# Moving the shared PSUM bank's hand-offs to other slots of the attention step on the tensor, scalar and vector engines

A Trainium2 kernel in raw Bass, reviewed for correctness before it was run.

## The reference

~~~python
import numpy as np
import jax
import jax.numpy as jnp
def _softmax(x, axis=-1):
    return jax.nn.softmax(x, axis=axis)
def _gelu(x):
    return jax.nn.gelu(x, approximate=True)
def _silu(x):
    return jax.nn.silu(x)
def _sigmoid(x):
    return jax.nn.sigmoid(x)
def _layernorm(x, axis=-1, eps=1e-05):
    m = jnp.mean(x, axis=axis, keepdims=True)
    v = jnp.var(x, axis=axis, keepdims=True)
    return (x - m) / jnp.sqrt(v + eps)
def _scatter_add(tgt, idx, src, axis=0):
    return tgt.at[idx].add(src)
def _segment_sum(src, seg, n):
    return jax.ops.segment_sum(src, seg, n)
kernel_name = 'mk_macaron_d1_jaxref_r8_83ef56'
def setup_inputs(seed: int=0):
    np.random.seed(seed)
    _w = jnp.asarray
    def _L0_attn_setup():
        import jax, jax.numpy as jnp
        import numpy as np
        LN_EPS = 1e-05
        NUM_HEAD = 16
        key = jax.random.key(seed)
        ks = jax.random.split(key, 10)
        B, S, E = (2, 256, 128)
        sc = 0.02
        return {'x': jax.random.normal(ks[0], (B, S, E), jnp.float32), 'wq': jax.random.normal(ks[1], (E, E), jnp.float32) * sc, 'bq': jax.random.normal(ks[2], (E,), jnp.float32) * sc, 'wk': jax.random.normal(ks[3], (E, E), jnp.float32) * sc, 'bk': jax.random.normal(ks[4], (E,), jnp.float32) * sc, 'wv': jax.random.normal(ks[5], (E, E), jnp.float32) * sc, 'bv': jax.random.normal(ks[6], (E,), jnp.float32) * sc, 'wo': jax.random.normal(ks[7], (E, E), jnp.float32) * sc, 'bo': jax.random.normal(ks[8], (E,), jnp.float32) * sc, 'gamma': jnp.ones((E,), jnp.float32), 'beta': jnp.zeros((E,), jnp.float32)}
    _L0_attn_in = _L0_attn_setup()
    def _L0_ffn_setup():
        import jax, jax.numpy as jnp
        import numpy as np
        B, S, D = (1, 256, 128)
        E, K, F = (64, 8, 96)
        SF = 96
        C = 64
        ROUTED_SCALE = 1.0
        def _moe_forward(x, router_w, w_gate, w_up, w_down, ws_gate_up, ws_down):
            T = x.shape[0]
            logits = x.astype(jnp.float32) @ router_w.T
            probs = jax.nn.softmax(logits, axis=-1)
            topk_w, topk_ids = jax.lax.top_k(probs, K)
            topk_w = topk_w / jnp.sum(topk_w, axis=-1, keepdims=True)
            topk_w = topk_w.astype(x.dtype)
            N = T * K
            flat_e = topk_ids.reshape(-1)
            flat_w = topk_w.reshape(-1)
            tok = jnp.arange(N) // K
            onehot = flat_e[:, None] == jnp.arange(E)[None, :]
            pos = jnp.cumsum(onehot, axis=0)[jnp.arange(N), flat_e] - 1
            valid = pos < C
            idx = jnp.where(valid, flat_e * C + pos, E * C)
            x_buf = jnp.zeros((E * C + 1, x.shape[1]), x.dtype).at[idx].set(x[tok])
            xb = x_buf[:E * C].reshape(E, C, -1)
            g = jnp.einsum('ecd,edf->ecf', xb, w_gate)
            u = jnp.einsum('ecd,edf->ecf', xb, w_up)
            h = jax.nn.silu(g) * u
            y = jnp.einsum('ecf,efd->ecd', h, w_down).reshape(E * C, -1)
            safe = jnp.where(valid, idx, 0)
            contrib = y[safe] * (flat_w * valid.astype(flat_w.dtype))[:, None]
            routed = jax.ops.segment_sum(contrib, tok, num_segments=T)
            routed = routed * ROUTED_SCALE
            gu = x @ ws_gate_up
            sg, su = (gu[:, :SF], gu[:, SF:])
            shared = jax.nn.silu(sg) * su @ ws_down
            return routed + shared
        key = jax.random.key(seed)
        ks = jax.random.split(key, 7)
        w = 0.02
        return {'hidden_states': jax.random.normal(ks[0], (B, S, D), jnp.float32), 'router_w': jax.random.normal(ks[1], (E, D), jnp.float32) * w, 'w_gate': jax.random.normal(ks[2], (E, D, F), jnp.float32) * w, 'w_up': jax.random.normal(ks[3], (E, D, F), jnp.float32) * w, 'w_down': jax.random.normal(ks[4], (E, F, D), jnp.float32) * w, 'ws_gate_up': jax.random.normal(ks[5], (D, 2 * SF), jnp.float32) * w, 'ws_down': jax.random.normal(ks[6], (SF, D), jnp.float32) * w}
    _L0_ffn_in = _L0_ffn_setup()
    _d = {'L0_attn_x': _L0_attn_in['x'], 'L0_attn_wq': _L0_attn_in['wq'], 'L0_attn_bq': _L0_attn_in['bq'], 'L0_attn_wk': _L0_attn_in['wk'], 'L0_attn_bk': _L0_attn_in['bk'], 'L0_attn_wv': _L0_attn_in['wv'], 'L0_attn_bv': _L0_attn_in['bv'], 'L0_attn_wo': _L0_attn_in['wo'], 'L0_attn_bo': _L0_attn_in['bo'], 'L0_attn_gamma': _L0_attn_in['gamma'], 'L0_attn_beta': _L0_attn_in['beta'], 'L0_ffn_router_w': _L0_ffn_in['router_w'], 'L0_ffn_w_gate': _L0_ffn_in['w_gate'], 'L0_ffn_w_up': _L0_ffn_in['w_up'], 'L0_ffn_w_down': _L0_ffn_in['w_down'], 'L0_ffn_ws_gate_up': _L0_ffn_in['ws_gate_up'], 'L0_ffn_ws_down': _L0_ffn_in['ws_down']}
    _x0 = _d['L0_attn_x']
    _d['L0_attn_x'] = jax.random.normal(jax.random.fold_in(jax.random.key(seed), 1), (8, 512, 128), dtype=_x0.dtype)
    del _x0
    return _d
def reference(L0_attn_x, L0_attn_wq, L0_attn_bq, L0_attn_wk, L0_attn_bk, L0_attn_wv, L0_attn_bv, L0_attn_wo, L0_attn_bo, L0_attn_gamma, L0_attn_beta, L0_ffn_router_w, L0_ffn_w_gate, L0_ffn_w_up, L0_ffn_w_down, L0_ffn_ws_gate_up, L0_ffn_ws_down):
    def _L0_attn_ref(x, wq, bq, wk, bk, wv, bv, wo, bo, gamma, beta):
        import jax, jax.numpy as jnp
        import numpy as np
        LN_EPS = 1e-05
        NUM_HEAD = 16
        B, S, E = x.shape
        H = NUM_HEAD
        D = E // H
        Q = x @ wq + bq
        K = x @ wk + bk
        V = x @ wv + bv
        Q = Q.reshape(B * H, S, D)
        K = K.reshape(B * H, S, D)
        V = V.reshape(B * H, S, D)
        scores = jnp.einsum('bqd,bkd->bqk', Q, K) / jnp.sqrt(jnp.float32(D))
        attn = jax.nn.softmax(scores, axis=-1)
        ctx = jnp.einsum('bqk,bkd->bqd', attn, V)
        ctx = ctx.reshape(B, S, E)
        out = ctx @ wo + bo
        out = out + x
        mu = jnp.mean(out, axis=-1, keepdims=True)
        var = jnp.var(out, axis=-1, keepdims=True)
        out = (out - mu) * jax.lax.rsqrt(var + LN_EPS) * gamma + beta
        return out
    def _L0_ffn_ref(hidden_states, router_w, w_gate, w_up, w_down, ws_gate_up, ws_down):
        import jax, jax.numpy as jnp
        import numpy as np
        B, S, D = (1, 256, 128)
        E, K, F = (64, 8, 96)
        SF = 96
        C = 64
        ROUTED_SCALE = 1.0
        def _moe_forward(x, router_w, w_gate, w_up, w_down, ws_gate_up, ws_down):
            T = x.shape[0]
            logits = x.astype(jnp.float32) @ router_w.T
            probs = jax.nn.softmax(logits, axis=-1)
            topk_w, topk_ids = jax.lax.top_k(probs, K)
            topk_w = topk_w / jnp.sum(topk_w, axis=-1, keepdims=True)
            topk_w = topk_w.astype(x.dtype)
            N = T * K
            flat_e = topk_ids.reshape(-1)
            flat_w = topk_w.reshape(-1)
            tok = jnp.arange(N) // K
            onehot = flat_e[:, None] == jnp.arange(E)[None, :]
            pos = jnp.cumsum(onehot, axis=0)[jnp.arange(N), flat_e] - 1
            valid = pos < C
            idx = jnp.where(valid, flat_e * C + pos, E * C)
            x_buf = jnp.zeros((E * C + 1, x.shape[1]), x.dtype).at[idx].set(x[tok])
            xb = x_buf[:E * C].reshape(E, C, -1)
            g = jnp.einsum('ecd,edf->ecf', xb, w_gate)
            u = jnp.einsum('ecd,edf->ecf', xb, w_up)
            h = jax.nn.silu(g) * u
            y = jnp.einsum('ecf,efd->ecd', h, w_down).reshape(E * C, -1)
            safe = jnp.where(valid, idx, 0)
            contrib = y[safe] * (flat_w * valid.astype(flat_w.dtype))[:, None]
            routed = jax.ops.segment_sum(contrib, tok, num_segments=T)
            routed = routed * ROUTED_SCALE
            gu = x @ ws_gate_up
            sg, su = (gu[:, :SF], gu[:, SF:])
            shared = jax.nn.silu(sg) * su @ ws_down
            return routed + shared
        b, s, d = hidden_states.shape
        x = hidden_states.reshape(-1, d)
        out = _moe_forward(x, router_w, w_gate, w_up, w_down, ws_gate_up, ws_down)
        return out.reshape(b, s, d)
    x = L0_attn_x
    x = x + 0.5 * _L0_ffn_ref(_layernorm(x, axis=-1), L0_ffn_router_w, L0_ffn_w_gate, L0_ffn_w_up, L0_ffn_w_down, L0_ffn_ws_gate_up, L0_ffn_ws_down)
    x = x + _L0_attn_ref(_layernorm(x, axis=-1), L0_attn_wq, L0_attn_bq, L0_attn_wk, L0_attn_bk, L0_attn_wv, L0_attn_bv, L0_attn_wo, L0_attn_bo, L0_attn_gamma, L0_attn_beta)
    x = x + 0.5 * _L0_ffn_ref(_layernorm(x, axis=-1), L0_ffn_router_w, L0_ffn_w_gate, L0_ffn_w_up, L0_ffn_w_down, L0_ffn_ws_gate_up, L0_ffn_ws_down)
    return x
_drawn_inputs = setup_inputs
def setup_inputs(seed=0):
    import zlib
    import numpy as np
    out = dict(_drawn_inputs(seed))
    spreads = {'L0_attn_gamma': (1.0, 0.2), 'L0_attn_beta': (0.0, 0.1)}
    factors = {'L0_attn_wq': 8.0,
     'L0_attn_bq': 8.0,
     'L0_attn_wk': 8.0,
     'L0_attn_bk': 8.0,
     'L0_attn_wv': 8.0,
     'L0_attn_bv': 8.0,
     'L0_attn_wo': 8.0,
     'L0_attn_bo': 5.335,
     'L0_ffn_router_w': 8.0,
     'L0_ffn_w_gate': 8.0,
     'L0_ffn_w_up': 8.0,
     'L0_ffn_w_down': 8.0,
     'L0_ffn_ws_gate_up': 8.0,
     'L0_ffn_ws_down': 8.0}
    for name, (base, spread) in spreads.items():
        noise = np.random.default_rng([zlib.crc32(name.encode()), seed]).standard_normal(out[name].shape)
        drawn = base * np.exp(spread * noise) if base else spread * noise
        out[name] = jnp.asarray(drawn.astype(out[name].dtype))
    for name, factor in factors.items():
        out[name] = (out[name] * factor).astype(out[name].dtype)
    return out
~~~

## The kernel before

This version passed the check below.

Parts that the change does not touch are left out, as marked.

~~~python
from contextlib import ExitStack
import concourse.bass as bass
from concourse import mybir
F32 = mybir.dt.float32
BF16 = mybir.dt.bfloat16
U32 = mybir.dt.uint32
ALU = mybir.AluOpType
ACT = mybir.ActivationFunctionType
X = mybir.AxisListType.X
P = 128
def macaron_kernel(nc, x_in, wq, bq, wk, bk, wv, bv, wo, bo, gamma, beta,
                   router_w, w_gate, w_up, w_down, ws_gate_up, ws_down, out):
    B, S, D = x_in.shape
    T = B * S
    NT = T // P
    E, _, F = w_gate.shape
    K8, C = 8, 64
    NP2 = E // 2
    GT = 4
    NG = NT // GT
    NACC = 4
    ACC = T + C
    XW = D + E
    H, HD = 16, 8
    HS = S // H
    NH = P // HS
    NPART = 3
    NR = NPART * NPART * HD
    MR = P - 2
    SCALE = float(HD) ** -0.5
    LN_EPS = 1e-5
    NBUF = 4
    NPB = 8
    AW = 19072
    assert 2 * NACC == NPB and NH * HS == P and C * 2 == P and T % (P * GT) == 0
    x_rows = x_in.rearrange("b s d -> (b s) d")
    out_rows = out.rearrange("b s d -> (b s) d")
    xw_dram = [nc.dram_tensor(f"dispatch_rows{p}", [T, XW], F32, kind="Internal").ap() for p in range(2)]
    parts_dram = nc.dram_tensor("qk_parts", [4, 2 * NPART, P, P], BF16, kind="Internal").ap()
    ctx_dram = nc.dram_tensor("ctx", [4, P, 512], F32, kind="Internal").ap()
    acc_dram = [nc.dram_tensor(f"routed_sums{p}", [NACC * ACC, D], F32, kind="Internal").ap() for p in range(2)]
    with ExitStack() as ctx:
        def sb(name, shape, dt=F32):
            return ctx.enter_context(nc.sbuf_tensor(name, shape, dt))
        def sem(name):
            return ctx.enter_context(nc.semaphore(name))
        def wait(eng, s, value):
            if isinstance(s, Event):
                s, value = s.sem, value + s.base
            if isinstance(value, int) and value <= 0:
                return
            eng.wait_ge(s, value)
# ... lines 53 to 108 left out
        KT = carve(NT * E)
# ... lines 110 to 117 left out
        NGB = 16
# ... lines 119 to 122 left out
        NYB = 4
        y_r = [carve(D) for _ in range(NYB)]
        shh = [carve(GT * P) for _ in range(2)]
        QC = H * P
# ... lines 127 to 162 left out
        psum = ctx.enter_context(nc.psum_tensor("psum", [P, 8 * 512], F32))
# ... lines 164 to 265 left out
        def _(sp):
# ... lines 267 to 336 left out
            def attention():
# ... lines 338 to 356 left out
                def ctx_load(t, r):
                    wait_each(sp, (a_use, use("o", t - 2) + 1 if not isinstance(t, int) or t >= 2 else 0),
                              (a_cst, 16 * t + 16))
                    for k, dst in enumerate((num_r, den2_r)):
# ... lines 361 to 369 left out
                max_rows(0, 0)
                def step(n, r, end=NT):
                    mid = not isinstance(n, int)
                    if mid or n + 3 < end:
                        stack_load(n + 3, (r + 3) % NBUF)
                    if mid or n + 1 < end:
                        max_rows(n + 1, (r + 1) % NBUF)
                    if mid or n >= 1:
                        ctx_store(n - 1, (r - 1) % NBUF)
                    if mid or n + 4 < end:
                        stack_store(n + 4, r)
                    if mid or n >= 1:
                        ctx_load(n - 1, (r - 1) % NBUF)
                for n in range(NBUF):
# ... lines 384 to 396 left out
        def _(pool):
# ... lines 398 to 412 left out
            def ffn(f):
# ... lines 414 to 436 left out
                def shared_add(g, r):
                    wait(pool, f.shh, g + 2 if not isinstance(g, int) or g + 2 < NG else NG)
                    wait(pool, f.shy, g + 1)
                    xs = x_sb[:, bass.ds(g * GT, GT), :]
# ... lines 441 to 460 left out
                LEAD = 12
# ... lines 462 to 498 left out
            def center(t, r):
                xt = x_sb[:, bass.ds(t, 1), :].rearrange("p a d -> p (a d)")
                wait(pool, a_rs, 1 if isinstance(t, int) else 0)
                wait(pool, a_use, use("x", t - 2) + 1 if not isinstance(t, int) or t >= 2 else 0)
                pool.tensor_tensor(xn_r[r % 2], xt, mv[:, bass.ds(t, 1), 0].to_broadcast([P, D]), ALU.subtract)\
                    .then_inc(a_xc, 1)
# ... lines 505 to 510 left out
            def split(t, r):
                p1, p2, p3 = [part_r[r % 2].rearrange("p (qk c t) -> p c qk t", qk=2, c=3)[:, c] for c in range(3)]
                qk, res = [b[r % 2].rearrange("p (qk t) -> p qk t", qk=2) for b in (qk_r, res_r)]
                waits = [(a_read, use("q", t) + 1)]
                if not isinstance(t, int) or t >= 2:
                    waits.append((a_pst, 16 * (t - 1)))
                wait_apart(pool, *waits)
# ... lines 518 to 543 left out
        def _(dve):
# ... lines 545 to 642 left out
                        wait(dve, f.sca[k % 2], 16 * ((k - NYB) // 2 + 1) if k >= NYB else 0)
                        for half in range(2):
                            rows = slice(half * C, (half + 1) * C)
                            col = D + 2 * k + half
                            dve.tensor_scalar(y_r[k % NYB][rows, :], bank[4 + r][rows, j * D:(j + 1) * D],
                                              gat[k % NGB][rows, col:col + 1], None, ALU.mult).then_inc(f.ys.sem, 1)
                def add(g, r):
                    xs = x_sb[:, bass.ds(g * GT, GT), :]
                    for a in range(NACC - 1):
                        if a == 0:
                            wait(dve, f.accl[r], 16 * NACC * ((g - r) // 2 + 1) if isinstance(g, int)
                                        else 8 * NACC * (g - r) + 16 * NACC)
                        else:
                            wait(dve, f.add, 2 * g + a)
                        if a == NACC - 2:
                            wait(dve, f.pair, g + 1)
                        src = acc_r[r * NACC + a].rearrange("p (i d) -> p i d", i=GT)
                        ins = dve.tensor_tensor(xs, xs, src, ALU.add)
                        ins.then_inc((f.add if a < NACC - 2 else f.acca).sem, 1)
                def next_stats(g):
                    wait(dve, f.acca, g + 1)
                    for j in range(GT):
                        dve.bn_stats(stats[:, bass.ds(g * GT + j, 1), :].rearrange("p a c -> p (a c)"),
                                     x_sb[:, bass.ds(g * GT + j, 1), :].rearrange("p a d -> p (a d)")).then_inc(a_stat, 1)
                if f.p == 1:
                    with dve.Fori(0, NG // 2) as i:
                        for r in range(2):
                            add(2 * i + r, r)
                    return
                for i in range(NBUF):
                    if i == 2:
                        wait(dve, f.sca[0], 16 * (NP2 // 2))
                        wait(dve, f.sca[1], 16 * (NP2 // 2))
                    ins = dve.memset(k_st[i][:, :], -1.0)
                ins.then_inc(s_kini, 1)
                dve.wait_ge(s_watt, 16 * 13)
                for i in range(2):
                    dve.tensor_copy(wqk_sb[:, i * D:(i + 1) * D].rearrange("k (d j) -> k d j", d=HD),
                                    wqk_raw[:, i * D:(i + 1) * D].rearrange("k (j d) -> k d j", d=HD)).then_inc(s_wqk, 1)
                for g in range(NG):
                    add(g, g % 2)
                    next_stats(g)
                    if g == 0:
                        variance(0, GT, a_stat, a_aggr, a_ve)
                    if g == 1:
                        inverse_std(0, GT, 1, a_sd, a_rs)
                    if g == 4:
                        dve.wait_ge(s_vini, 2)
                    if g in (4, 5, 6):
                        v_copy(g - 4, g - 4)
            def attention():
                variance(GT, NT, a_stat, a_aggr, a_ve)
                inverse_std(GT, NT, 2, a_sd, a_rs)
                def row_max(t, r, p):
                    dve.wait_ge(a_S, 8 * t + (p + 1))
                    src = psum[:, (p % 2) * 1024:(p % 2) * 1024 + 1024].rearrange("p (a k) -> p a k", a=2)
                    dve.tensor_reduce(mx_r[r % 2][:, 2 * p:2 * p + 2], src, X, ALU.max).then_inc(a_mx, 1)
                def max_high(t, r):
                    dve.wait_ge(a_mx, 8 * t + 8)
                    hl = mhl_r[r % 2].rearrange("p (g h q) -> p g h q", g=NH, h=2)
                    mx = mx_r[r % 2].rearrange("p (g q) -> p g q", g=NH)
                    dve.tensor_copy(hl[:, :, 0, :], mx).then_inc(a_hi, 1)
                def max_low(t, r):
                    dve.wait_ge(a_hi, t + 1)
                    hl = mhl_r[r % 2].rearrange("p (g h q) -> p g h q", g=NH, h=2)
                    mx = mx_r[r % 2].rearrange("p (g q) -> p g q", g=NH)
                    dve.tensor_tensor(hl[:, :, 1, :], mx, hl[:, :, 0, :], ALU.subtract).then_inc(a_hl, 1)
                def ctx_div(t, r):
                    dve.wait_ge(a_cd[r % 2], lap(t, r % 2, 2, 16 * 2))
                    dve.reciprocal(den2_r[r % 2], den2_r[r % 2]).then_inc(a_rc, 1)
                    dve.wait_ge(a_rc, t + 1)
                    wait(dve, a_use, use("o", t - 2) + 1 if not isinstance(t, int) or t >= 2 else 0)
                    dve.tensor_tensor(cT_r[r % 2], num_r[r % 2], den2_r[r % 2], ALU.mult).then_inc(a_ct, 1)
                def z_add(t):
                    dve.wait_ge(a_use, use("o", t) + 1)
                    dve.wait_ge(a_zb, t + 1)
                    z = z_sb[:, bass.ds(t * P, P)]
                    dve.tensor_tensor(z, bank[7][:, 0:P], z, ALU.add).then_inc(a_read, 1)
                def z_stats(t):
                    dve.wait_ge(a_read, use("o", t) + 1)
                    dve.bn_stats(statz[:, bass.ds(t, 1), :].rearrange("p a c -> p (a c)"),
                                 z_sb[:, bass.ds(t * P, P)]).then_inc(a_zs, 1)
                for p in range(8):
                    row_max(0, 0, p)
                max_high(0, 0)
                max_low(0, 0)
                for p in range(8):
                    row_max(1, 1, p)
                max_high(1, 1)
                max_low(1, 1)
                def step(n, r, end=NT):
                    mid = not isinstance(n, int)
                    at = lambda k: (r + k) % NBUF
                    for p in range(8):
                        if mid or n + 2 < end:
                            row_max(n + 2, at(2), p)
                        if p == 2 and (mid or n >= 2):
                            ctx_div(n - 2, at(-2))
                        if p == 4 and (mid or n + 3 < end):
                            v_copy(n + 3, at(3))
                        if p == 5 and (mid or n >= 2):
                            z_add(n - 2)
                    if mid or n + 2 < end:
                        max_high(n + 2, at(2))
                        max_low(n + 2, at(2))
                    if mid or n >= 2:
                        z_stats(n - 2)
                for n in range(NBUF):
                    step(n, n)
                with dve.Fori(1, NT // NBUF - 2) as i:
                    for r in range(NBUF):
                        step(NBUF * i + r, r)
                for n in range(NT - 2 * NBUF, NT):
                    step(n, n % NBUF)
                for t in (NT - 2, NT - 1):
                    ctx_div(t, t % NBUF)
                    z_add(t)
                    z_stats(t)
                for t in range(NT):
                    dve.wait_ge(a_zs, t + 1)
                    dve.bn_aggr(mvz[:, t, :], statz[:, t, :]).then_inc(a_za, 1)
                dve.wait_ge(a_za, NT)
                dve.tensor_scalar(rstdz[:], mvz[:, :, 1], LN_EPS, None, ALU.add).then_inc(a_zve, 1)
                dve.wait_ge(a_zsd, 1)
                dve.reciprocal(rstdz[:], rstdz[:]).then_inc(a_zrs, 1)
                dve.wait_ge(a_zrs, 1)
                dve.scalar_tensor_tensor(out=negm[:], in0=mvz[:, :, 0], scalar=-1.0, in1=rstdz[:],
                                         op0=ALU.mult, op1=ALU.mult).then_inc(a_znm, 1)
                dve.wait_ge(a_xb, NT)
                for g in range(NG):
                    z = z_sb[:, g * GT * P:(g + 1) * GT * P].rearrange("p (i d) -> p i d", i=GT)
                    xs = x_sb[:, g * GT:(g + 1) * GT, :]
                    dve.wait_ge(a_fin1, g + 1)
                    dve.tensor_tensor(xs, xs, z, ALU.add).then_inc(a_fin, 1)
                    dve.wait_ge(a_fin, g + 1)
                    for t in range(g * GT, (g + 1) * GT):
                        dve.bn_stats(stats[:, t, :], x_sb[:, t, :]).then_inc(ffns[1].stat.sem, 1)
            for i in range(NT):
                if i % (NT // 4) == 0:
                    dve.wait_ge(s_x[i // (NT // 4)], 16)
                dve.bn_stats(stats[:, i, :], x_sb[:, i, :]).then_inc(ffns[0].stat.sem, 1)
            dve.wait_ge(s_rwp, 1)
            dve.tensor_copy(rwT[:], bank[0][:, 0:E]).then_inc(s_rws, 1)
            ffn(ffns[0])
            attention()
            ffn(ffns[1])
        @block.scalar
        def _(act):
            def ffn(f):
                wait(act, f.ve, 1)
                act.activation(rstd[:], rstd[:], ACT.Sqrt).then_inc(f.sd.sem, 1)
                def route(g, r):
                    wait(act, f.xtp, g + 1)
                    wait(act, f.lg, g - 1)
                    act.activation(xT_r[r], bank[r][:], ACT.Copy).then_inc(f.xts.sem, 1)
                    act.activation(xT_all[:, bass.ds(g * (GT * P), GT * P)], bank[r][:], ACT.Copy).then_inc(f.xts.sem, 1)
                    wait(act, f.d, GT * (g + 1))
                    wait(act, f.w, g - 1)
                    act.activation(e_r[r], d_r[r], ACT.Exp).then_inc(f.ex.sem, 1)
                route(0, 0)
                route(1, 1)
                with act.Fori(1, NG // 2) as i:
                    for r in range(2):
                        route(2 * i + r, r)
                for b in range(4):
                    wait(act, f.ktp, b + 1)
                    act.activation(KT[:, b * 512:(b + 1) * 512], bank[4 + b][:], ACT.Copy).then_inc(f.kts.sem, 1)
                def shared_up(g, r):
                    wait(act, f.shp, g + 1)
                    wait(act, f.shh, g - 1)
                    act.activation(shs[r][0:F, :], bank[r][0:F, :], ACT.Silu).then_inc(f.shs.sem, 1)
                    act.activation(shu[r][0:F, :], bank[2 + r][0:F, :], ACT.Copy).then_inc(f.shc.sem, 1)
                def shared_out(g, r):
                    wait(act, f.sho, g + 1)
                    wait(act, f.shx, g - 1)
                    act.activation(shy[r], bank[4 + r][:], ACT.Copy, scale=0.5).then_inc(f.shy.sem, 1)
                shared_up(0, 0)
                shared_up(1, 1)
                shared_out(0, 0)
                with act.Fori(1, NG // 2) as i:
                    for r in range(2):
                        shared_up(2 * i + r, r)
                        shared_out(2 * i + (r - 1), 1 - r)
                shared_out(NG - 1, 1)
                for q in range(NP2 // 2):
                    r = q % 2
                    wait(act, f.gtp, q + 1)
                    wait(act, f.gu, q - 1)
                    act.activation(gT[r], bank[r][:, 0:2 * P], ACT.Copy).then_inc(f.gts.sem, 1)
                    wait(act, f.gu, q + 1)
                    wait(act, f.hid, q - 1)
                    act.activation(sil[r][0:F, :], bank[2 + r][0:F, 0:4 * C], ACT.Silu).then_inc(f.sil.sem, 1)
            def attention():
                def std(first, last, count):
                    act.wait_ge(a_ve, count)
                    act.activation(rstd[:, first:last], rstd[:, first:last], ACT.Sqrt).then_inc(a_sd, 1)
                std(0, GT, 1)
                def xT_copy(t, r):
                    act.wait_ge(a_use, use("x", t) + 1)
                    act.activation(xTt_r[r % 2], bank[7][:, 0:P], ACT.Copy).then_inc(a_read, 1)
                def qk_copy(t, r):
                    act.wait_ge(a_use, use("q", t) + 1)
                    wait(act, a_parts, t - 1)
                    for i in range(2):
                        ins = act.activation(qk_r[r % 2][:, i * P:(i + 1) * P].rearrange("p (s g) -> p g s", g=NH),
                                             bank[7][:, i * P:(i + 1) * P].rearrange("p (g s) -> p g s", g=NH),
                                             ACT.Identity, bias=bqk_sb[:, i:i + 1])
                    ins.then_inc(a_read, 1)
                def max_copy(t, r):
                    act.wait_ge(a_use, use("m", t) + 1)
                    if not isinstance(t, int) or t >= 2:
                        act.wait_ge(a_mrow[(r - 2) % NBUF], lap(t - 2, (r - 2) % NBUF, NBUF, 16))
                    act.activation(mT_r[r % 2].rearrange("m (c g) -> m g c", g=NH),
                                   bank[7][0:8, 0:2 * P].bitcast(BF16).rearrange("m (g c) -> m g c", g=NH),
                                   ACT.Copy).then_inc(a_read, 1)
                def ctx_copy(t, r):
                    act.wait_ge(a_PV, 4 * t + 4)
                    if not isinstance(t, int) or t >= 2:
                        act.wait_ge(a_cd[r % 2], lap(t - 2, r % 2, 2, 16 * 2))
                    act.activation(ctx_r[r % 2], bank[6][:, :], ACT.Copy).then_inc(a_cx, 1)
                def step(n, r, end=NT):
                    mid = not isinstance(n, int)
                    for tau in range(16):
                        kt, g = tau // 4, tau % 4
                        act.wait_ge(a_ST, 16 * n + (tau + 1))
                        if g == 0:
                            wait(act, a_PV, 4 * n + (kt - 1))
                        act.activation(p_r[tau % NPB], bank[4 + tau % 2][:, :], ACT.Exp, scale=SCALE).then_inc(a_P, 1)
                        if tau == 1 and (mid or n + 4 < end):
                            xT_copy(n + 4, r)
                        if tau == 3 and (mid or n + 1 < end):
                            max_copy(n + 1, (r + 1) % NBUF)
                        if tau == 5 and (mid or n >= 1):
                            ctx_copy(n - 1, (r - 1) % NBUF)
                        if tau == 7 and (mid or n + 4 < end):
                            qk_copy(n + 4, r)
                for t in range(NBUF):
                    if t == 3:
                        std(GT, NT, 2)
                    xT_copy(t, t)
                    qk_copy(t, t)
                max_copy(0, 0)
                for n in range(NBUF):
                    step(n, n)
                with act.Fori(1, NT // NBUF - 1) as i:
                    for r in range(NBUF):
                        step(NBUF * i + r, r)
                for n in range(NT - NBUF, NT):
                    step(n, n % NBUF)
                ctx_copy(NT - 1, (NT - 1) % NBUF)
                act.wait_ge(a_zve, 1)
                act.activation(rstdz[:], rstdz[:], ACT.Sqrt).then_inc(a_zsd, 1)
                act.wait_ge(a_znm, 1)
                for t in range(NT):
                    z = z_sb[:, t * P:(t + 1) * P]
                    act.activation(z, z, ACT.Identity, scale=rstdz[:, t:t + 1], bias=negm[:, t:t + 1]).then_inc(a_zn, 1)
            ffn(ffns[0])
            attention()
            ffn(ffns[1])
        @block.tensor
        def _(pe):
            def ffn(f):
                def route(g, r):
                    wait(pe, f.xn, g + 1)
                    wait(pe, f.xts, 2 * (g - 1))
                    for j in range(GT):
                        ins = pe.transpose(bank[r][:, j * P:(j + 1) * P], xn_sb[:, r, j, :], ident[:])
                    ins.then_inc(f.xtp.sem, 1)
                    wait(pe, f.xts, 2 * g + 1)
                    wait(pe, f.d, GT * (g - 1))
                    for j in range(GT):
                        ins = pe.matmul(bank[2 + r][:, j * E:(j + 1) * E], xT_r[r][:, j * P:(j + 1) * P], rwT[:],
                                        start=True, stop=True)
                    ins.then_inc(f.lg.sem, 1)
                route(0, 0)
                route(1, 1)
                with pe.Fori(1, NG // 2) as i:
                    for r in range(2):
                        route(2 * i + r, r)
                wait(pe, f.key, NG)
                for u in range(NT // 2):
                    ins = pe.transpose(bank[4 + u // 4][:, (u % 4) * P:(u % 4 + 1) * P], key[:, u * P:(u + 1) * P], ident[:])
                    if u % 4 == 3:
                        ins.then_inc(f.ktp.sem, 1)
                pe.wait_ge(s_wsh, 32)
                def up(g, r):
                    wait(pe, f.shc, g - 1)
                    pe.matmul(bank[r][0:F, :], wsgu_sb[:, 0:F], xT_all[:, bass.ds(g * (GT * P), GT * P)],
                              start=True, stop=True)
                    pe.matmul(bank[2 + r][0:F, :], wsgu_sb[:, F:2 * F], xT_all[:, bass.ds(g * (GT * P), GT * P)],
                              start=True, stop=True).then_inc(f.shp.sem, 1)
                def down(g, r):
                    wait(pe, f.shh, g + 1)
                    wait(pe, f.shy, g - 1)
                    for j in range(GT):
                        ins = pe.matmul(bank[4 + r][:, j * D:(j + 1) * D], shh[r][0:F, j * P:(j + 1) * P], wsd_sb[:],
                                        start=True, stop=True)
                    ins.then_inc(f.sho.sem, 1)
                wait(pe, f.xts, 2 * NG)
                wait(pe, f.kts, 4)
                up(0, 0)
                up(1, 1)
                down(0, 0)
                with pe.Fori(1, NG // 2) as i:
                    up(2 * i, 0)
                    down(2 * i - 1, 1)
                    up(2 * i + 1, 1)
                    down(2 * i, 0)
                down(NG - 1, 1)
                wait(pe, f.rnd, 32)
                pe.transpose(bank[6][0:C, 0:E], slots[0:E, :], ident[0:E, 0:E]).then_inc(f.slp.sem, 1)
                pe.wait_ge(s_wexp, 48)
                def slots_t(q):
                    r = q % 2
                    wait(pe, f.gts, q - 1)
                    for j in range(2):
                        k = 2 * q + j
                        wait(pe, f.gat[k % NGB], 16 * (k // NGB + 1))
                        ins = pe.transpose(bank[r][:, j * P:(j + 1) * P], gat[k % NGB][:, 0:D], ident[:])
                    ins.then_inc(f.gtp.sem, 1)
                def down_e(q):
                    r = q % 2
                    wait(pe, f.hid, q + 1)
                    wait(pe, f.ys, 4 * (q - 1))
                    for j in range(2):
                        for half in range(2):
                            e = 4 * q + 2 * j + half
                            rows = slice(half * C, (half + 1) * C)
                            ins = pe.matmul(bank[4 + r][rows, j * D:(j + 1) * D],
                                            hid[r][0:F, (2 * j + half) * C:(2 * j + half + 1) * C], wd_sb[:, e, :],
                                            start=True, stop=True)
                    ins.then_inc(f.y.sem, 1)
                wait(pe, f.shc, NG)
                wait(pe, f.shy, NG)
                slots_t(0)
                for q in range(NP2 // 2):
                    r = q % 2
                    wait(pe, f.gts, q + 1)
                    wait(pe, f.hid, q - 1)
                    for w, off in ((wg_sb, 0), (wu_sb, 4 * C)):
                        for m in range(4):
                            ins = pe.matmul(bank[2 + r][0:F, off + m * C:off + (m + 1) * C], w[:, 4 * q + m, :],
                                            gT[r][:, m * C:(m + 1) * C], start=True, stop=True)
                    ins.then_inc(f.gu.sem, 1)
                    if q + 1 < NP2 // 2:
                        slots_t(q + 1)
                    if q:
                        down_e(q - 1)
                down_e(NP2 // 2 - 1)
            pe.wait_ge(s_cst, 2)
            pe.wait_ge(s_wr, 16)
            pe.transpose(bank[0][:, 0:E], rw_sb[:], ident[0:E, 0:E]).then_inc(s_rwp, 1)
            pe.wait_ge(s_rws, 1)
            def attention():
                def misc(kind, t):
                    i = use(kind, t)
                    wait(pe, a_read, i)
                def xT(t, r):
                    pe.wait_ge(a_xn, t + 1)
                    misc("x", t)
                    pe.transpose(bank[7][:, 0:P], xn_r[r % 2], ident[:]).then_inc(a_use, 1)
                def qk(t, r):
                    misc("q", t)
                    for i in range(2):
                        ins = pe.matmul(bank[7][:, i * P:(i + 1) * P], wqk_sb[:, i * D:(i + 1) * D], xTt_r[r % 2],
                                        start=True, stop=True)
                    ins.then_inc(a_use, 1)
                def v(t, r):
                    misc("v", t)
                    for g in range(NH):
                        for jj in range(4):
                            ins = pe.matmul(bank[7][jj * 32:(jj + 1) * 32, g * 32:(g + 1) * 32],
                                            xTt_r[r % 2][:, g * HS:(g + 1) * HS],
                                            wv_sb[:].rearrange("e (k jj d) -> e jj k d", k=4, jj=4)[:, jj, :, :],
                                            start=True, stop=True, tile_position=(0, jj * 32))
                    ins.then_inc(a_use, 1)
                def maxT(t, r):
                    pe.wait_ge(a_hl, t + 1)
                    misc("m", t)
                    for g in range(NH):
                        ins = pe.transpose(bank[7][0:8, g * P // 2:(g + 1) * P // 2].bitcast(BF16),
                                           mhl_r[r % 2][:, 8 * g:8 * g + 8], identb[:])
                    ins.then_inc(a_use, 1)
                def proj(t, r):
                    pe.wait_ge(a_ct, t + 1)
                    misc("o", t)
                    pe.matmul(bank[7][:, 0:D], cT_r[r % 2], wo_sb[:], start=True, stop=True).then_inc(a_use, 1)
                def scores(t, r, tau):
                    g, qt = tau // 4, tau % 4
                    if tau == 0:
                        pe.wait_ge(a_stk[r], lap(t, r, NBUF, 16 * (NPART + 1)))
                    if tau % 2 == 0:
                        wait(pe, a_mx, 8 * t + (tau // 2 - 1))
                    rows = slice(0, MR)
                    ins = pe.matmul(bank[tau % 4][:, :], heads(q_st[r], rows, g)[:, qt * P:(qt + 1) * P],
                                    heads(k_st[r], rows, g), start=True, stop=True)
                    if tau % 2:
                        ins.then_inc(a_S, 1)
                def scores_t(t, r, tau):
                    kt, g = tau // 4, tau % 4
                    if tau == 0:
                        pe.wait_ge(a_mrow[r], lap(t, r, NBUF, 16))
                    wait(pe, a_P, 16 * t + (tau - 1))
                    rows = slice(0, P)
                    keys = heads(k_st[r], rows, g)[:, kt * P:(kt + 1) * P]
                    pe.matmul(bank[4 + tau % 2][:, :], keys, heads(q_st[r], rows, g), start=True, stop=True)\
                      .then_inc(a_ST, 1)
                def pv(t, r, kt):
                    pe.wait_ge(a_P, 16 * t + (4 * kt + 4))
                    if kt == 0:
                        wait(pe, a_cx, t)
                        pe.wait_ge(a_read, use("v", t) + 1)
                    for g in range(NH):
                        ins = pe.matmul(bank[6][32 * g:32 * g + 32, :], v_r[r][:, g, kt, :], p_r[(4 * kt + g) % NPB],
                                        start=(kt == 0), stop=(kt == 3), tile_position=(0, 32 * g))
                    ins.then_inc(a_PV, 1)
                def step(n, r, end=NT):
                    mid = not isinstance(n, int)
                    at = lambda k: (r + k) % NBUF
                    for tau in range(16):
                        if tau == 0 and (mid or n + 4 < end):
                            xT(n + 4, r)
                        if tau == 3 and (mid or n + 1 < end):
                            maxT(n + 1, at(1))
                        if tau == 6 and (mid or n + 4 < end):
                            qk(n + 4, r)
                        if tau == 9 and (mid or n + 3 < end):
                            v(n + 3, at(3))
                        if tau == 12 and (mid or n >= 2):
                            proj(n - 2, at(-2))
                        scores_t(n, r, tau)
                        if mid or n + 2 < end:
                            scores(n + 2, at(2), tau)
                        if tau == 3 and (mid or n >= 1):
                            pv(n - 1, at(-1), 3)
                        if tau % 4 == 3 and tau > 3:
                            pv(n, r, tau // 4 - 1)
                pe.wait_ge(s_wqk, 2)
                wait(pe, ffns[0].ys, 2 * NP2)
                def prep(t):
                    xT(t, t)
                    qk(t, t)
                    if t < 3:
                        v(t, t)
                for t in range(3):
                    prep(t)
                for tau in range(16):
                    scores(0, 0, tau)
                prep(3)
                for tau in range(16):
                    scores(1, 1, tau)
                    if tau == 1:
                        maxT(0, 0)
                for n in range(NBUF):
                    step(n, n)
                with pe.Fori(1, NT // NBUF - 1) as i:
                    for r in range(NBUF):
                        step(NBUF * i + r, r)
                for n in range(NT - NBUF, NT):
                    step(n, n % NBUF)
                pv(NT - 1, (NT - 1) % NBUF, 3)
                for t in (NT - 2, NT - 1):
                    proj(t, t % NBUF)
            ffn(ffns[0])
            attention()
            ffn(ffns[1])
_INS = ["L0_attn_x", "L0_attn_wq", "L0_attn_bq", "L0_attn_wk", "L0_attn_bk", "L0_attn_wv", "L0_attn_bv", "L0_attn_wo",
        "L0_attn_bo", "L0_attn_gamma", "L0_attn_beta", "L0_ffn_router_w", "L0_ffn_w_gate", "L0_ffn_w_up",
        "L0_ffn_w_down", "L0_ffn_ws_gate_up", "L0_ffn_ws_down"]
def kernel(**inputs):
    import numpy as np
    import concourse.bacc as bacc
    from concourse.bass_utils import run_bass_kernel_spmd
    nc = bacc.Bacc("TRN2", target_bir_lowering=False, num_devices=1)
    arrays, args = {}, []
    for name in _INS:
        a = np.ascontiguousarray(inputs[name])
        arrays[f"in_{name}"] = a
        args.append(nc.dram_tensor(f"in_{name}", a.shape, mybir.dt.from_np(a.dtype), kind="ExternalInput").ap())
    out = nc.dram_tensor("out_x", inputs["L0_attn_x"].shape, F32, kind="ExternalOutput").ap()
    macaron_kernel(nc, *args, out)
    r = run_bass_kernel_spmd(nc, [arrays], core_ids=[0])
    return r.results[0]["out_x"]
~~~

## The change

The attention step passes five small products per tile (transposed x, row maxima, q/k, v and the output projection) through the one PSUM bank 7, between the large score matmuls. The change shifts several of these hand-offs inside the 16-slot step. The scalar engine evacuates transposed x one slot earlier, and the tensor engine issues v and the projection later. The vector engine's `z_add` moves back to match, so that each producer and reader meet with less stalling while the order of uses of the bank stays the same.

~~~diff
--- before.py
+++ after.py
@@ -739,9 +739,9 @@
                         if p == 2 and (mid or n >= 2):
                             ctx_div(n - 2, at(-2))
                         if p == 4 and (mid or n + 3 < end):
                             v_copy(n + 3, at(3))
-                        if p == 5 and (mid or n >= 2):
+                        if p == 6 and (mid or n >= 2):
                             z_add(n - 2)
                     if mid or n + 2 < end:
                         max_high(n + 2, at(2))
                         max_low(n + 2, at(2))
@@ -867,9 +867,9 @@
                         act.wait_ge(a_ST, 16 * n + (tau + 1))
                         if g == 0:
                             wait(act, a_PV, 4 * n + (kt - 1))
                         act.activation(p_r[tau % NPB], bank[4 + tau % 2][:, :], ACT.Exp, scale=SCALE).then_inc(a_P, 1)
-                        if tau == 1 and (mid or n + 4 < end):
+                        if tau == 0 and (mid or n + 4 < end):
                             xT_copy(n + 4, r)
                         if tau == 3 and (mid or n + 1 < end):
                             max_copy(n + 1, (r + 1) % NBUF)
                         if tau == 5 and (mid or n >= 1):
@@ -1065,11 +1065,11 @@
                         if tau == 3 and (mid or n + 1 < end):
                             maxT(n + 1, at(1))
                         if tau == 6 and (mid or n + 4 < end):
                             qk(n + 4, r)
-                        if tau == 9 and (mid or n + 3 < end):
+                        if tau == 10 and (mid or n + 3 < end):
                             v(n + 3, at(3))
-                        if tau == 12 and (mid or n >= 2):
+                        if tau == 14 and (mid or n >= 2):
                             proj(n - 2, at(-2))
                         scores_t(n, r, tau)
                         if mid or n + 2 < end:
                             scores(n + 2, at(2), tau)
~~~

## The check

The check is the build for the chip, then a run in the instruction-level simulator with its race detector on. The run must end, and the outputs must be finite and agree with the reference within bounds. The ways it can end:

A. it passes
B. a data race: two accesses to the same memory (SBUF, PSUM or DRAM) that nothing orders, a PSUM bank conflict among them
C. a semaphore race: a wait that different increments can meet, or an increment or clear that is not ordered with a wait and can change what the wait sees
D. deadlock or hang: instructions wait on each other for ever, whether the build finds the cycle, the simulator stops, or the run times out
E. NaN or inf turns up in an output or on the way
F. wrong values: finite, but they differ from the reference by more than the check allows
G. a read of memory that was never written or still holds another tile's data, or an access out of bounds
H. the build refuses the kernel: no space, an operand or instruction that the hardware rules do not allow, or a check of the builder such as low-precision accumulation
I. the chip stops the program with an error

## The review, before the run

**Bank 7 ownership.** This bank carries the most risk. PE writes it in `xT`, `maxT`, `qk`, `v` and `proj`. ACT reads x, m and q; DVE reads v and o. `misc` makes PE wait for `a_read` to reach the use's own index, and each reader waits for `use(kind, t) + 1` on `a_use`.

The indices hold only if PE's program order of kinds is unchanged. It was 0, 3, 6, 9, 12 and is now 0, 3, 6, 10, 14, so it is still x, m, q, v, o. The conditions on `n` and `end` are untouched, so the first and last steps skip the same uses. `a_read` is incremented by two engines, but PE does not issue use i until i reads are done. Each value therefore has one possible producer.

**Deadlock, v.**
- `v(n+3)` now precedes `scores_t(n, 10)`. It needs `qk_copy`, which ACT runs after exp 7, and that depends on `scores_t` 7.
- DVE reaches `v_copy` after `row_max` 4, which needs scores 9. Scores 9 is ahead of `v` in PE order.
- PE's later `scores` at tau 12 wait for `a_mx` 8t+5, that is `row_max` 0 to 4, all ahead of `v_copy`. Scores 14 need `row_max` 5, after `v_copy`, whose `v` was issued at slot 10. There is no cycle.

**Deadlock, projection.** This place deserves the least trust, since both sides moved.
- `proj(n-2)` at tau 14 needs `a_ct` from `ctx_div` (p == 2) and the read by `v_copy` (p == 4).
- DVE reaches `z_add` after `row_max` 6, which needs scores 12 and 13. Both are ahead of `proj` on PE.
- Scores 14 need only `row_max` 0 to 5, also ahead of `z_add`.
- `row_max` 7 waits for scores 15, behind `proj`, and sits after `z_add`. No cycle closes.
- `ctx_div(n-2)` depends on SP's `ctx_load(n-2)` from step n-1 and on `proj(n-4)` from step n-2, so both are past.

**Step boundary.** `xT(n+4)` at tau 0 waits for `z_add(n-3)`, in DVE step n-1 at p == 6. That needs scores 13 and `proj` of PE step n-1, both already issued. `z_add` also waits for `a_zb`, the same cross-step dependence as before.

**ACT at tau 0.** `xT_copy(n+4)` follows exp 0, which waits for `a_ST` 16n+1. PE issues `xT` before that `scores_t`, so the wait is met without further PE work.

The copy overwrites `xTt_r[n % 2]`, last read by `v(n+2)` in step n-1. The `a_use` value waited for lies beyond that `v`, so it orders the two. `v(n+3)`, now later, reads the other buffer; that buffer's next write, `xT_copy(n+5)`, waits for an `xT` behind it. Exp order and `a_P` counts are unchanged.

**Other buffers.**
- `v_r`: moving `v` later takes it further past `pv(n-1, 3)` at tau 3.
- `num_r`, `den2_r`, `cT_r`: guarded by `use("o", t-2) + 1`, whose value is unchanged.
- `z_sb`: `z_stats` still waits for `a_read` at `use("o", t) + 1`, at the end of the step, after `z_add`.
- `p_r`: the `a_PV` waits and the `pv` positions are untouched.
- Banks 0 to 5: the `a_mx` and `a_P` guards are untouched.

**Trip counts.** With NT = 32, PE and ACT loop over n = 4 to 27 and unroll 28 to 31. DVE loops over 4 to 23 and unrolls 24 to 31. Each engine still emits one use or read per kind and tile. In steps 30 and 31 `row_max` is absent, and `z_add` waits only for `proj`, which waits only for `ctx_div` and the earlier read. The epilogue for tiles 30 and 31 is unchanged.

**Numerics and build.** No operand, shape, dtype or instruction changes, so values and legality are as in the passing version. The bodies of `use`, `v_copy` and some Pool and SP waits are not shown. What remains open is a hidden wait that relied on the old slots, though later producers and value-based waits make that unlikely.

A 95%, B 1%, C 1%, D 2%, E 0%, F 1%, G 0%, H 0%, I 0%.

Forecast: A.

## The result

The version passed the check.

## An earlier try

An earlier version of this change deadlocked:

~~~text
DeadlockException: Deadlock detected!
simulate(): machine quiescent with 6 timeline(s) still parked — deadlock:
  core 0 I-1285: parked on SemWait { wait: SyncWait { sync_type: semaphore, id: 199, ant_name: Some("a_misc_read"), wait_mode: sem_ge_imm, wait_value: Some(23), wait_reg: None }, receive_overhead_ns: 8 }
  core 0 I-263: parked on SemWait { wait: SyncWait { sync_type: semaphore, id: 221, ant_name: Some("a_ctx_copied"), wait_mode: sem_ge_imm, wait_value: Some(1), wait_reg: None }, receive_overhead_ns: 0 }
  core 0 I-2901: parked on SemWait { wait: SyncWait { sync_type: semaphore, id: 212, ant_name: Some("a_scores_in_psum"), wait_mode: sem_ge_imm, wait_value: Some(29), wait_reg: None }, receive_overhead_ns: 7 }
  core 0 I-2903: parked on DeviceAcquire { device: Engine { engine: DVE, component: WAIT_STAGE }, role: OTHER, parts: DeviceParts { mask: 65535, mode: 0 } }
  core 0 I-4654: parked on SemWait { wait: SyncWait { sync_type: semaphore, id: 218, ant_name: Some("a_scoresT_in_psum"), wait_mode: sem_ge_imm, wait_value: Some(25), wait_reg: None }, receive_overhead_ns: 4 }
[cut]
~~~

From that version to this one:

~~~diff
--- before.py
+++ after.py
@@ -734,19 +734,19 @@
                     mid = not isinstance(n, int)
                     at = lambda k: (r + k) % NBUF
                     for p in range(8):
                         if mid or n + 2 < end:
                             row_max(n + 2, at(2), p)
                         if p == 2 and (mid or n >= 2):
                             ctx_div(n - 2, at(-2))
                         if p == 4 and (mid or n + 3 < end):
                             v_copy(n + 3, at(3))
-                        if p == 5 and (mid or n >= 2):
+                        if p == 6 and (mid or n >= 2):
                             z_add(n - 2)
                     if mid or n + 2 < end:
                         max_high(n + 2, at(2))
                         max_low(n + 2, at(2))
                     if mid or n >= 2:
                         z_stats(n - 2)
                 for n in range(NBUF):
                     step(n, n)
                 with dve.Fori(1, NT // NBUF - 2) as i:
@@ -862,23 +862,23 @@
                     act.activation(ctx_r[r % 2], bank[6][:, :], ACT.Copy).then_inc(a_cx, 1)
                 def step(n, r, end=NT):
                     mid = not isinstance(n, int)
                     for tau in range(16):
                         kt, g = tau // 4, tau % 4
                         act.wait_ge(a_ST, 16 * n + (tau + 1))
                         if g == 0:
                             wait(act, a_PV, 4 * n + (kt - 1))
                         act.activation(p_r[tau % NPB], bank[4 + tau % 2][:, :], ACT.Exp, scale=SCALE).then_inc(a_P, 1)
-                        if tau == 1 and (mid or n + 4 < end):
+                        if tau == 0 and (mid or n + 4 < end):
                             xT_copy(n + 4, r)
                         if tau == 3 and (mid or n + 1 < end):
                             max_copy(n + 1, (r + 1) % NBUF)
-                        if tau == 9 and (mid or n >= 1):
+                        if tau == 5 and (mid or n >= 1):
                             ctx_copy(n - 1, (r - 1) % NBUF)
                         if tau == 7 and (mid or n + 4 < end):
                             qk_copy(n + 4, r)
                 for t in range(NBUF):
                     if t == 3:
                         std(GT, NT, 2)
                     xT_copy(t, t)
                     qk_copy(t, t)
                 max_copy(0, 0)
@@ -1060,21 +1060,21 @@
                     mid = not isinstance(n, int)
                     at = lambda k: (r + k) % NBUF
                     for tau in range(16):
                         if tau == 0 and (mid or n + 4 < end):
                             xT(n + 4, r)
                         if tau == 3 and (mid or n + 1 < end):
                             maxT(n + 1, at(1))
                         if tau == 6 and (mid or n + 4 < end):
                             qk(n + 4, r)
-                        if tau == 9 and (mid or n + 3 < end):
+                        if tau == 10 and (mid or n + 3 < end):
                             v(n + 3, at(3))
-                        if tau == 12 and (mid or n >= 2):
+                        if tau == 14 and (mid or n >= 2):
                             proj(n - 2, at(-2))
                         scores_t(n, r, tau)
                         if mid or n + 2 < end:
                             scores(n + 2, at(2), tau)
                         if tau == 3 and (mid or n >= 1):
                             pv(n - 1, at(-1), 3)
                         if tau % 4 == 3 and tau > 3:
                             pv(n, r, tau // 4 - 1)
                 pe.wait_ge(s_wqk, 2)
~~~

## Which parts matter

Each of these was run through the same check:

- the change without its part at lines 743 to 743 (from `if p == 5 and (mid or n >= 2):`) of the kernel before: passed the check
- the change without its part at lines 871 to 871 (from `if tau == 1 and (mid or n + 4 < end):`) of the kernel before: passed the check
- the change without its part at lines 1069 to 1071 (from `if tau == 9 and (mid or n + 3 < end):`) of the kernel before: passed the check

## Why

The moves change when bank 7 changes hands, not in what order. The nearest risk is a hang, where a reader is placed behind work that PE can issue only after that read.

**The earlier try.** It differs from the kernel before, in the places printed, only in `ctx_copy`, which stood at `tau == 9` instead of `tau == 5`. In PE's code order `scores_t(n, 7)` and `scores(n+2, 7)` come first, then `pv(n, 0)`, then `scores_t(n, 8)`. In ACT's order exp 8 and exp 9 come before that `ctx_copy(n-1)`. `pv(n, 0)` runs `wait(pe, a_cx, t)`, which needs `ctx_copy(n-1)`. ACT cannot reach that copy before `scores_t(n, 9)`, which stands behind `pv(n, 0)`.

The parked waits agree:
- `a_scoresT_in_psum` at 25 is `16 * n + (tau + 1)` with n = 1 and tau = 8, so ACT stands at exp 8.
- `a_ctx_copied` at 1 is the value `pv(1, 0)` asks for. A store on SP may ask for the same value; its body is left out.
- `a_scores_in_psum` at 29 is `8 * t + (p + 1)` with t = 3 and p = 4. DVE therefore lacks `scores(3, 9)`, which PE issues in step 1 after the blocked place.

Step 0 escapes because `wait` skips a value of 0. The present version has the copy at 5 again, which needs this step's `scores_t` no further than 5. By the code, 7 would be the last slot that does not close this cycle (not run).

**`xT_copy` at tau 0.** PE issues `xT(n+4)` ahead of `scores_t(n, 0)`, so ACT's `a_use` wait asks for nothing later. The deadline is `maxT` at tau 3, whose `misc` wait needs this read and which stands before `scores_t(n, 3)`. An `xT_copy` at tau 3 would wait behind `scores_t(n, 3)` and hang (not run).

**`v` at 10 against `v_copy` at p == 4.** DVE reaches `v_copy` after `row_max` 4, which needs scores 9. `v` comes before scores 10 on PE. Scores 14 wait for `8 * t + (tau // 2 - 1)`, that is `row_max` 5, which stands behind `v_copy`. `v` at 15 would close a cycle there (not run).

**`proj` at 14 against `z_add` at p == 6.** `z_add` follows `row_max` 6, which needs scores 13, ahead of `proj`. Scores 12 need `row_max` 4 and scores 14 need `row_max` 5, both ahead of `z_add`. With `proj` at 14, a `z_add` at p == 3 would hang: scores 12 would need `row_max` 4 behind `z_add`, while `z_add` needs `proj` behind scores 12 (not run).

**Order and data.** PE still issues the uses of each step in the order x, m, q, v, o, so each `use` index keeps its meaning and `a_read` is met use by use. `xT_copy(n+4)` overwrites the `xTt_r` buffer that `v(n+2)` read one step before; the awaited `a_use` value lies past that `v`. `cT_r` and `num_r` keep their `use("o", t - 2) + 1` guards. No operand or instruction changes, so the numbers stay.

**The runs with a part left out.** Without the `z_add` move, without the `xT_copy` move, and without the `v` and `proj` moves, the kernel passed each time. So none of the parts left out is needed for the rest to pass the check. `z_add` at p == 5 with `proj` at 14 passes because `row_max` 4 is still ahead of `z_add`.

The evidence does not settle whether the moves save time, nor each move alone. The bodies of `use` and `v_copy` are left out.

## On a chip

No run on a chip is shown, so the pass leaves open whether the bank 7 hand-offs stay clear of a collision under real timing. The Trainium skill's page "PSUM — Partial Sum Buffer" says overlapping accesses to one bank and quadrant by two engines raise an error, and that increments attached to an engine instruction fire on its completion. In the code shown, the bank 7 products and reads carry their increments that way.

## The review in hindsight

The forecast was right. The deciding step was to put each DVE reader of bank 7 beside the next `a_mx`-gated `scores` on PE: scores 12 need `row_max` 0 to 4, scores 14 need 0 to 5, and both come ahead of `z_add` at p == 6. That comparison shows `proj` at 14 closes no cycle through these gates, and the passing run without the `z_add` move agrees with the same count. Checking that x, m, q, v, o keep their order settled the `use` indices.

The review was also right that the `pv` positions are untouched. It did not work out the gate on bank 6, `wait(pe, a_cx, t)` against `ctx_copy`, where the earlier try hung; this change does not move that copy, so the forecast did not suffer from it.

One sentence is loose: "`z_add` waits only for `proj`" for steps 30 and 31 leaves out `a_zb`, which the review names elsewhere.

## What to carry to other kernels

When a step on an in-order engine moves to another slot, list what it waits for and what waits for it, in each engine's code order. A copy that frees a bank must stand ahead of any wait, on its own engine, for work that the bank's writer issues after waiting for that copy: the earlier try put `ctx_copy` behind exp 8, whose scores PE issued only after the `pv` that waited for the copy. For a bank shared by several products, check too that the order of uses is the same after the move.
